# A change to a kernel

A Trainium2 kernel in Tile. Each change is traced through the code before it is run; then its result is given, and at the end why.

## The inputs

From the reference program:

~~~python
kernel_name = 'mk_cond_seq_d4_seqx_r4_36b2bd'
~~~

The reference program's inputs, by name, type and shape:

~~~text
x: float32 [64, 64, 256]
cond_256: float32 [64, 64]
L0_cond_norm_w: float32 [256, 64]
L0_cond_up_w: float32 [2048, 256]
L0_cond_down_w: float32 [256, 1024]
L1_cond_attn_gamma_w: float32 [256, 64]
L1_cond_attn_beta_w: float32 [256, 64]
L1_cond_W_q: float32 [256, 256]
L1_cond_W_k: float32 [256, 256]
L1_cond_W_v: float32 [256, 256]
L1_cond_W_o: float32 [256, 256]
L1_cond_attn_alpha_w: float32 [256, 64]
L1_cond_ffn_gamma_w: float32 [256, 64]
L1_cond_ffn_beta_w: float32 [256, 64]
L1_cond_gate_w: float32 [1024, 256]
L1_cond_hidden_w: float32 [1024, 256]
L1_cond_out_w: float32 [256, 1024]
L1_cond_out_b: float32 [256]
L1_cond_ffn_alpha_w: float32 [256, 64]
L2_cond_weight: float32 [256]
L2_cond_bias: float32 [256]
L2_cond_lin_w: float32 [256, 64]
L2_cond_lin_b: float32 [256]
L3_cond_Wd: float32 [128, 256]
L3_cond_bd: float32 [128]
L3_cond_Wu: float32 [256, 128]
L3_cond_bu: float32 [256]
L3_cond_Wdd: float32 [32768, 64]
L3_cond_bdd: float32 [32768]
L3_cond_Wdu: float32 [32768, 64]
L3_cond_bdu: float32 [32768]
~~~

## The kernel

This version passes the check below. Parts that the changes do not touch are left out, as marked.

~~~python
from contextlib import ExitStack
import concourse.bass as bass
import concourse.tile as tile
from concourse import mybir
from concourse.masks import make_identity
from concourse._compat import with_exitstack
F32 = mybir.dt.float32
F32R = mybir.dt.float32r
BF16 = mybir.dt.bfloat16
AF = mybir.ActivationFunctionType
ALU = mybir.AluOpType
AX = mybir.AxisListType
PSUM = bass.MemoryType.PSUM
DRAM = bass.MemoryType.DRAM
P = 128
NB = 64
L = 64
D = 256
NTOK = NB * L
T = 512
NBLK = NTOK // T
BB = T // L
TT = T // P
FF = 1024
BN = 128
X1 = 5
MAGIC = 12582912.0
V_NORM, V_AG, V_AB, V_AA, V_FG, V_FB, V_FA, V_LIN = range(8)
@with_exitstack
def tile_kernel(ctx: ExitStack, tc, xT, x, condT, cw, upT, downT, qkvT, woT, ghT, outT_w,
                vecs, rows, g1, g2, gb, out):
    nc = tc.nc
    const = ctx.enter_context(tc.tile_pool(name="const", bufs=1))
    wts = ctx.enter_context(tc.tile_pool(name="wts", bufs=1))
    main = ctx.enter_context(tc.tile_pool(name="main", bufs=1))
    dram = ctx.enter_context(tc.tile_pool(name="dram", bufs=1, space=DRAM))
    x1d = dram.tile([NTOK, D], F32, name="x1d")
    x2d = dram.tile([NTOK, D], F32, name="x2d")
    alphad = dram.tile([3, NB, D], F32, name="alphad")
    s1d = dram.tile([2, NB, 128, BN], F32, name="s1d")
    s2d = dram.tile([2, NB, 64, D], F32, name="s2d")
    pools = {}
    side = ExitStack()
    pools["kv"] = side.enter_context(tc.tile_pool(name="kv", bufs=1, side="right"))
    phase = ExitStack()
    pools["a"] = phase.enter_context(tc.tile_pool(name="a", bufs=1))
    pools["ps"] = phase.enter_context(tc.tile_pool(name="psa", bufs=1, space=PSUM))
    pools["tags"] = dict(mm=8)
    uid = [0]
    def bank(tag):
        uid[0] += 1
        tags = pools["tags"]
        if tag not in tags:
            tag = "mm"
        return pools["ps"].tile([P, 512], F32, tag=tag, bufs=tags[tag], name=f"{tag}_{uid[0]}")
    def banks(tag, n):
        uid[0] += 1
        return pools["ps"].tile([P, n, 512], F32, tag=tag, bufs=pools["tags"][tag], name=f"{tag}_{uid[0]}")
    def block(name):
        return main.tile([P, TT, D], F32, tag="x1", bufs=X1, name=name)
    def tok(ap, i):
        return ap[i * T:(i + 1) * T, :].rearrange("(t p) d -> p t d", p=P)
    def mm3(out, l, r, first, last):
        nc.tensor.matmul(out, lhsT=l[0], rhs=r[0], start=first, stop=False)
        nc.tensor.matmul(out, lhsT=l[0], rhs=r[1], start=False, stop=False)
        nc.tensor.matmul(out, lhsT=l[1], rhs=r[0], start=False, stop=last)
    def b3(ap):
        return ap.rearrange("p (b l) -> p b l", l=L)
    ordered = ExitStack()
    ordered.enter_context(tc.manual_schedule(engines={mybir.EngineType.PE, mybir.EngineType.Activation, mybir.EngineType.DVE, mybir.EngineType.Pool}))
    ident = const.tile([P, P], F32, name="ident")
    make_identity(nc, ident)
    nhalf = const.tile([P, TT], F32, name="nhalf")
    nc.gpsimd.memset(nhalf, -0.5)
    ct = const.tile([P, NB], F32, name="ct")
    cwn = main.tile([64, D], F32, tag="st", bufs=2, name="cwn")
    nc.sync.dma_start(out=ct[0:64], in_=condT)
    nc.scalar.dma_start(out=cwn, in_=cw[:, V_NORM, :])
    gl = pools["a"].tile([P, NB], F32, name="gl")
    cv = const.tile([P, 8, 2, NB], F32, name="cv")
    vc = const.tile([P, 7, 2], F32, name="vc")
    w2 = const.tile([P, 2], F32, name="w2")
    par = const.tile([P, 2], F32, name="par")
    def bc(v, c, i):
        return cv[:, v, c, i * BB:(i + 1) * BB].unsqueeze(2).broadcast_to([P, BB, L])
    def cond_vector(cwv, pb, o=0):
        for c in range(2):
            nc.tensor.matmul(pb[:, o + c * NB:o + (c + 1) * NB], lhsT=cwv[:, c * P:(c + 1) * P], rhs=ct[0:64],
                             start=True, stop=True)
        return pb[:, o:o + 2 * NB].rearrange("p (c b) -> p c b", c=2)
    def cond_norm():
        nc.vector.tensor_scalar(cv[:, V_NORM], cond_vector(cwn, bank("mm")), 1.0, None, ALU.add)
    crest = {}
    def cond_load():
        nc.sync.dma_start(out=vc, in_=vecs)
        bo = crest["bo"] = main.tile([NB, D], F32, tag="xg", bufs=2, name="bo")
        nc.sync.dma_start(out=bo, in_=rows[0:1, :].broadcast_to([NB, D]))
        for v0 in (1, 5):
            n = min(4, 8 - v0)
            cwt = crest[v0] = main.tile([64, 4, D], F32, tag="x1", bufs=X1, name=f"cwt{v0}")
            nc.sync.dma_start(out=cwt[:, :n], in_=cw[:, v0:v0 + n, :])
    def cond_rest():
        part = const.tile([P, 1], mybir.dt.int32, name="part")
        nc.gpsimd.iota(part, pattern=[[0, 1]], base=0, channel_multiplier=1)
        pbit = const.tile([P, 1], mybir.dt.int32, name="pbit")
        nc.vector.tensor_scalar(pbit, part, 16, None, ALU.bitwise_and)
        pf = const.tile([P, 1], F32, name="pf")
        nc.vector.tensor_copy(pf, pbit)
        nc.vector.tensor_scalar(par[:, 1:2], pf, 1.0 / 16.0, None, ALU.mult)
        nc.vector.tensor_scalar(par[:, 0:1], pf, -1.0 / 16.0, 1.0, ALU.mult, ALU.add)
        nc.vector.tensor_tensor(w2, vc[:, 1, :], vc[:, 1, :], ALU.mult)
        bo = crest["bo"]
        al = main.tile([NB, 3, D], F32, tag="xn", bufs=1, name="al")
        pbs = [bank("mm") for _ in range(3)]
        for v0 in (1, 5):
            for v in range(v0, min(v0 + 4, 8)):
                cond_vector(crest[v0][:, v - v0], pbs[v0 // 5], 2 * NB * (v - v0))
        for i, v in enumerate((V_AA, V_FA)):
            nc.tensor.matmul(pbs[2][:NB, i * D:(i + 1) * D], lhsT=ct[0:64], rhs=crest[1 + 4 * i][:, v - 1 - 4 * i],
                             start=True, stop=True)
        src = [pb.rearrange("p (v c b) -> p v c b", c=2, b=NB) for pb in pbs]
        nc.vector.tensor_copy(cv[:, 1:5], src[0])
        nc.vector.tensor_copy(cv[:, 5:7], src[1][:, 0:2])
        nc.vector.tensor_copy(al[:, 0:2], pbs[2][:NB].rearrange("b (i d) -> b i d", i=2))
        th = main.tile([P, 2, NB], F32, tag="st", bufs=2, name="th")
        for c in range(2):
            nc.scalar.activation(th[:, c], src[1][:, 2, c], AF.Tanh, bias=vc[:, 3, c:c + 1])
        nc.vector.tensor_tensor(al[:, 2], al[:, 1], bo, ALU.mult)
        nc.gpsimd.dma_start(out=alphad.rearrange("v b d -> b v d"), in_=al)
        for c in range(2):
            nc.vector.tensor_scalar(th[:, c], th[:, c], vc[:, 2, c:c + 1], vc[:, 1, c:c + 1], ALU.add, ALU.mult)
            nc.vector.tensor_scalar(cv[:, V_LIN, c], th[:, c], vc[:, 2, c:c + 1], None, ALU.add)
    class Splitter:
        def __init__(self, eng, *jobs):
            self.eng = eng
            self.todo = [(hi, lo, src.rearrange("(c p) n -> p c n", p=P), c, slice(j, j + step))
                         for hi, lo, src, kc, n, step in jobs for c in range(kc) for j in range(0, n, step)]
            self.there = []
        def load(self):
            if self.todo:
                hi, lo, v, c, js = self.todo.pop(0)
                uid[0] += 1
                st = main.tile([P, 512], F32, tag="st", bufs=2, name=f"st{uid[0]}")[:, :js.stop - js.start]
                nc.sync.dma_start(out=st, in_=v[:, c, js])
                self.there.append((hi[:, c, js], lo[:, c, js], st))
        def turn(self):
            if self.there:
                hi, lo, st = self.there.pop(0)
                nc.scalar.copy(hi, st)
                self.eng.tensor_tensor(lo, st, hi.bitcast(F32), ALU.subtract)
            self.load()
    def two(pool, name, kc, n):
        return [pool.tile([P, kc, n], F32R, name=f"{name}{k}") for k in range(2)]
    qkv = two(wts, "qkv", 2, 3 * D)
    wo = two(wts, "wo", 2, D)
    def rsqrt(ss, scale, eps, name, n=TT):
        ms = main.tile([P, TT], F32, tag="ms", bufs=2, name=f"ms_{name}")
        nc.gpsimd.tensor_scalar(ms[:, :n], ss, scale, eps, ALU.mult, ALU.add)
        rs = main.tile([P, TT], F32, tag="rs", bufs=2, name=f"rs_{name}")
        nc.gpsimd.tensor_tensor(rs[:, :n], ms[:, :n], nhalf[:, :n], ALU.pow)
        return rs
    def rms(xb, name):
        ss = main.tile([P, TT], F32, tag="ss", bufs=2, name=f"ss{name}")
        for t in range(TT):
            junk = main.tile([P, D], F32, tag="junk", bufs=1, name=f"junk{name}_{t}")
            nc.scalar.activation(junk, xb[:, t], AF.Square, accum_out=ss[:, t:t + 1])
        return rsqrt(ss, 1.0 / D, 1e-6, name)
    def parts(name):
        return [main.tile([P, 2, T], F32R, tag=k, bufs=2, name=f"{k}{name}") for k in ("xh", "xl")]
    def split(hl, c, xs, eng=None):
        nc.scalar.copy(hl[0][:, c], xs)
        (eng or nc.vector).tensor_tensor(hl[1][:, c], xs, hl[0][:, c].bitcast(F32), ALU.subtract)
    def norm_tm(xb, rs, name, scalar=False):
        xn = main.tile([P, TT, D], F32, tag="xn", bufs=1, name=f"xn{name}")
        for t in range(TT):
            if scalar:
                nc.scalar.activation(xn[:, t], xb[:, t], AF.Copy, scale=rs[:, t:t + 1])
            else:
                nc.vector.tensor_scalar(xn[:, t], xb[:, t], rs[:, t:t + 1], None, ALU.mult)
        return xn, parts(name)
    def norm_turn(xn, hl, i, c, vg, vb):
        pt = bank("mm")
        for t in range(TT):
            nc.tensor.transpose(pt[:, t * P:(t + 1) * P], xn[:, t, c * P:(c + 1) * P], ident)
        uid[0] += 1
        xg = main.tile([P, T], F32, tag="xg", bufs=2, name=f"xg{uid[0]}")
        nc.vector.tensor_tensor(b3(xg), b3(pt), bc(vg, c, i), ALU.mult)
        nc.gpsimd.tensor_tensor(b3(xg), b3(xg), bc(vb, c, i), ALU.add)
        return lambda: split(hl, c, xg, nc.gpsimd)
    def norm_fm(*args):
        norm_turn(*args)()
    def load_rows(which, tag, i):
        at = pools["bc"].tile([P, TT, D], F32, tag=tag, bufs=1, name=f"rows{which}_{i}")
        for h in range(2):
            src = alphad[which, i * BB:(i + 1) * BB, :].rearrange("(t h) d -> h t d", h=2)[h:h + 1]
            nc.sync.dma_start(out=at[h * 64:(h + 1) * 64], in_=src.broadcast_to([64, TT, D]))
        return at
    GC = 512
    gen_left = [(g, sd, k) for g, sd in ((g1, s1d), (g2, s2d)) for k in range(16384 // (2 * GC))]
    gen_loaded, gen_made = [], []
    def gen_load():
        if gen_left:
            g, sd, k = gen_left.pop(0)
            ks = slice(k * 2 * GC, (k + 1) * 2 * GC)
            uid[0] += 1
            gt = pools["a"].tile([P, 2 * GC], F32, tag="gt", bufs=4, name=f"gt{uid[0]}")
            nc.sync.dma_start(out=gt, in_=g[:, ks])
            gen_loaded.append((gt, sd.rearrange("s b x y -> b s (x y)")[:, :, ks]))
    def gen_make():
        if gen_loaded:
            gt, dst = gen_loaded.pop(0)
            pb = [bank("gen") for _ in range(2)]
            for s, c in ((0, 0), (1, 1), (0, 1), (1, 0)):
                h = slice(s * 64, (s + 1) * 64)
                nc.tensor.matmul(pb[s][c * 64:(c + 1) * 64], lhsT=gl[h], rhs=gt[h, c * GC:(c + 1) * GC],
                                 start=True, stop=True, tile_position=(64 * s, 64 * c))
            gen_made.append((pb, dst))
    def gen_store():
        if gen_made:
            pb, dst = gen_made.pop(0)
            uid[0] += 1
            stg = pools["a"].tile([P, 2, GC], F32, tag="stg", bufs=2, name=f"stg{uid[0]}")
            for s in range(2):
                nc.scalar.copy(stg[:, s], pb[s])
            for c in range(2):
                nc.gpsimd.dma_start(out=dst[:, :, c * GC:(c + 1) * GC], in_=stg[c * 64:(c + 1) * 64])
    def l0(hooks):
        pool = pools["a"]
        up = two(pool, "up", 2, 2 * FF)
        wq = pool.tile([P, 8, D], BF16, name="wq")
        sa = const.tile([P, 2], F32, name="sa")
        sb = const.tile([P, 4], F32, name="sb")
        wm = sb[:, 1:2]
        blk, til = {}, {}
        ups = {}
        def load_up(j, *queues):
            js = slice(j * 512, (j + 1) * 512)
            ups[j] = main.tile([P, 2, 512], F32, tag="x1", bufs=X1, name=f"upst{j}")
            n = 2 // len(queues)
            for k, queue in enumerate(queues):
                cs = slice(k * n, (k + 1) * n)
                queue.dma_start(out=ups[j][:, cs], in_=upT.rearrange("(c p) n -> p c n", p=P)[:, cs, js])
        def half_hi(j, c):
            nc.scalar.copy(up[0][:, c, j * 512:(j + 1) * 512], ups[j][:, c])
        def half_lo(j, c):
            js = slice(j * 512, (j + 1) * 512)
            nc.vector.tensor_tensor(up[1][:, c, js], ups[j][:, c], up[0][:, c, js].bitcast(F32), ALU.subtract)
        def ternary_load():
            wd = pools["kv"].tile([P, 8, D], F32, tag="kb", bufs=2, name="wd")
            til["wd"] = [wd[:, 4 * j:4 * j + 4] for j in range(2)]
            for j in range(2):
                nc.sync.dma_start(out=til["wd"][j], in_=downT.rearrange("(f p) d -> p f d", p=P)[:, 4 * j:4 * j + 4, :])
        def ternary():
            for j in range(2):
                wj = main.tile([P, 4, D], F32, tag="xn", bufs=1, name=f"wj{j}")
                nc.scalar.activation(wj, til["wd"][j], AF.Abs, accum_out=sa[:, j:j + 1])
        def ternary_rest():
            wd, ones = til.pop("wd"), til.pop("ones")
            nc.vector.tensor_tensor(sb[:, 0:1], sa[:, 0:1], sa[:, 1:2], ALU.add)
            pb = bank("mm")
            nc.tensor.matmul(pb[:, 0:1], lhsT=ones, rhs=sb[:, 0:1], start=True, stop=True)
            nc.vector.tensor_scalar(sb[:, 1:2], pb[:, 0:1], 1.0 / (FF * D), 1e-5, ALU.mult, ALU.max)
            nc.vector.reciprocal(sb[:, 2:3], sb[:, 1:2])
            for j in range(2):
                wj = main.tile([P, 4, D], F32, tag="xn", bufs=1, name=f"wk{j}")
                nc.vector.tensor_scalar(wj, wd[j], sb[:, 2:3], MAGIC, ALU.mult, ALU.add)
                nc.vector.tensor_scalar(wj, wj, -MAGIC, 1.0, ALU.add, ALU.min)
                nc.vector.tensor_scalar(wq[:, 4 * j:4 * j + 4, :], wj, -1.0, None, ALU.max)
        def prep_load(i):
            xf = pool.tile([P, 2, T], F32, tag="xf", bufs=1, name=f"xf{i}")
            src = xT.rearrange("(c p) t -> p c t", p=P)[:, :, i * T:(i + 1) * T]
            if i == 0:
                for c in range(2):
                    nc.sync.dma_start(out=xf[:, c], in_=src[:, c])
                load_up(0, nc.sync, nc.scalar)
            else:
                nc.sync.dma_start(out=xf, in_=src)
            xt = block(f"xt{i}")
            nc.sync.dma_start(out=xt, in_=tok(x, i))
            blk[i] = [xt, xf, parts(f"l0_{i}"), None]
        def prep_parts(i):
            xf, hl = blk[i][1:3]
            xss = []
            for c in range(2):
                xs = main.tile([P, T], F32, tag="xg", bufs=2, name=f"xs{i}_{c}")
                nc.vector.tensor_tensor(b3(xs), b3(xf[:, c]), bc(V_NORM, c, i), ALU.mult)
                xss.append(xs)
            for c in range(2):
                yield
                split(hl, c, xss[c])
        def prep_scale(i):
            blk[i][1] = rms(blk[i][0], f"l0_{i}")
        def first(tiles):
            for n in tiles:
                til[n] = pool.tile([P, FF], F32, tag="h", bufs=2, name=f"h{n}")
                til[n, 0] = bank("up"), bank("up")
            for k, off in enumerate((FF, 0)):
                o = slice(off, off + 512)
                for c in range(2):
                    for n in tiles:
                        xh, xl = blk[n // TT][2]
                        ts = slice(n % TT * P, (n % TT + 1) * P)
                        mm3(til[n, 0][k], (xh[:, c, ts], xl[:, c, ts]), (up[0][:, c, o], up[1][:, c, o]), c == 0, c == 1)
        def upper(n, ch, part=None):
            i, t = divmod(n, TT)
            xt, rs, (xh, xl), _ = blk[i]
            ts = slice(t * P, (t + 1) * P)
            if ch == 0 and part is None:
                til[n] = pool.tile([P, FF], F32, tag="h", bufs=2, name=f"h{n}")
            h = til[n]
            if part is None:
                til[n, ch] = pg, pv = bank("up"), bank("up")
                for dst, off in ((pg, FF), (pv, 0)):
                    o = slice(off + ch * 512, off + (ch + 1) * 512)
                    for c in range(2):
                        mm3(dst, (xh[:, c, ts], xl[:, c, ts]), (up[0][:, c, o], up[1][:, c, o]), c == 0, c == 1)
            pg, pv = til.pop((n, ch))
            g = pool.tile([P, 512], F32, tag="g", bufs=2, name=f"g{n}_{ch}")
            nc.scalar.activation(g, pg, AF.Gelu, scale=rs[:, t:t + 1])
            nc.vector.scalar_tensor_tensor(h[:, ch * 512:(ch + 1) * 512], pv, rs[:, t:t + 1], g,
                                           ALU.mult, ALU.mult)
        def quant(n):
            h = til[n]
            am = pool.tile([P, 4], F32, tag="am", bufs=4, name=f"am{n}")
            nc.vector.tensor_reduce(am[:, 0:1], h, AX.X, ALU.max, apply_absolute_value=True)
            nc.vector.tensor_scalar(am[:, 1:2], am[:, 0:1], 1e-5, 1.0 / 127.0, ALU.max, ALU.mult)
            nc.vector.reciprocal(am[:, 2:3], am[:, 1:2])
            nc.vector.tensor_scalar(h, h, am[:, 2:3], MAGIC, ALU.mult, ALU.add)
            q = pool.tile([P, FF], BF16, tag="q", bufs=2, name=f"q{n}")
            nc.vector.tensor_scalar(q, h, -MAGIC, 127.0, ALU.add, ALU.min)
            qt = pool.tile([P, 8, P], BF16, tag="qt", bufs=3, name=f"qt{n}")
            nc.sync.dma_start_transpose(out=qt, in_=q)
            til[n] = (am, qt)
        def lower(n):
            i, t = divmod(n, TT)
            am, qt = til.pop(n)
            if t == 0:
                blk[i][3] = block(f"x1_{i}")
            xt, x1 = blk[i][0], blk[i][3]
            nc.vector.tensor_scalar(am[:, 3:4], am[:, 1:2], wm, None, ALU.mult)
            py = bank("mm")
            for f in range(8):
                nc.tensor.matmul(py[:, :D], lhsT=qt[:, f, :], rhs=wq[:, f, :], start=f == 0, stop=f == 7)
            nc.vector.scalar_tensor_tensor(x1[:, t], py[:, :D], am[:, 3:4], xt[:, t], ALU.mult, ALU.add)
            if t == TT - 1:
                nc.gpsimd.dma_start(out=tok(x1d, i), in_=x1)
                del blk[i]
        def warm(n):
            pb = bank("mm")
            for _ in range(n):
                nc.tensor.transpose(pb[:, :P], ident, ident)
        load_up(2, nc.scalar, nc.scalar)
        prep_load(0)
        nc.sync.dma_start(out=ct[64:128], in_=condT)
        load_up(3, nc.sync)
        gen_load()
        load_up(1, nc.sync)
        gen_load()
        til["ones"] = pool.tile([P, P], F32, name="ones")
        nc.scalar.activation(sa, nhalf[:, 0:2], AF.Gelu)
        nc.gpsimd.memset(til["ones"], 1.0)
        warm(12)
        half_hi(2, 0)
        cond_norm()
        warm(8)
        for c, _ in enumerate(prep_parts(0)):
            if c == 0:
                half_lo(2, 0)
            else:
                half_hi(2, 1)
        half_lo(2, 1)
# ... lines 372 to 374 left out
        prep_scale(0)
        first((0, 1))
        nc.vector.tensor_scalar(gl, ct, 0.1, None, ALU.mult)
        gen_make()
        gen_make()
        for j in (3, 1):
            for c in range(2):
                half_hi(j, c)
                half_lo(j, c)
        upper(0, 0, "rest")
        upper(1, 0, "rest")
        gen_store()
        gen_store()
        gen_load()
        gen_load()
        N = NBLK * TT
        for n in range(N + 2):
            if n < N:
                if n > 1:
                    upper(n, 0)
                if n % 2 == 0 and n > 0:
                    gen_make()
                    gen_make()
                    gen_load()
                    gen_load()
                    gen_store()
                    gen_store()
                upper(n, 1)
                if n == 0:
# ... lines 404 to 406 left out
                if n == 2:
                    ternary_rest()
                if n % TT == 0 and n // TT + 1 < NBLK:
                    prep_load(n // TT + 1)
                if n % TT == 1 and n // TT + 1 < NBLK:
                    for _ in prep_parts(n // TT + 1):
                        pass
                if n % TT == 2 and n // TT + 1 < NBLK:
                    prep_scale(n // TT + 1)
            if n == N - 1:
                quant(n)
            for hook in hooks.get(n, ()):
                hook()
            if n < N - 1:
                quant(n)
            if n == 3:
                lower(0)
            if n >= 3:
                lower(n - 2)
    ablk, units = {}, {}
    def a_start(i):
        a_load(i)
        a_begin(i)
        a_scale(i)
    def a_load(i):
        x1 = block(f"ax1_{i}")
        nc.sync.dma_start(out=x1, in_=tok(x1d, i))
        ablk[i] = dict(x1=x1)
    def a_begin(i):
        ablk[i]["rs"] = rms(ablk[i]["x1"], f"a{i}")
    def a_scale(i):
        ablk[i]["n"] = norm_tm(ablk[i]["x1"], ablk[i]["rs"], f"a{i}")
    def a_norm(i, c):
        norm_fm(*ablk[i]["n"], i, c, V_AG, V_AB)
    def a_val(i, tp):
        kv, vx = pools["kv"], pools["vx"]
        xh, xl = ablk[i]["n"][1]
        pv = bank("mm")
# ... lines 445 to 454 left out
        vb = kv.tile([P, TT, 2, 8, 32], F32, tag="vb", bufs=2, name=f"vb{i}")
# ... lines 456 to 459 left out
        ablk[i]["qf"] = kv.tile([P, 2, T], F32, tag="qf", bufs=2, name=f"qf{i}")
        ablk[i]["kb"] = kv.tile([P, 2, BB, 2, L], F32, tag="kb", bufs=2, name=f"kb{i}")
    def a_qk(i, m, which):
        xh, xl = ablk[i]["n"][1]
        dst = bank("mm")
        o = slice(which * D + m * P, which * D + (m + 1) * P)
        for c in range(2):
            mm3(dst, (qkv[0][:, c, o], qkv[1][:, c, o]), (xh[:, c], xl[:, c]), c == 0, c == 1)
        if which == 0:
            nc.scalar.copy(ablk[i]["qf"][:, m], dst)
        else:
            for e in range(2):
                nc.scalar.activation(ablk[i]["kb"][:, m, :, e, :], b3(dst), AF.Copy, scale=par[:, e:e + 1])
    def a_ahead(i, k):
        [lambda: a_norm(i, 0), lambda: a_norm(i, 1), lambda: a_val(i, 0), lambda: a_val(i, 1),
         lambda: a_qk(i, 0, 1), lambda: a_qk(i, 0, 0), lambda: a_qk(i, 1, 1), lambda: a_qk(i, 1, 0)][k]()
    def a_score(w):
        i, tp = w // 2, w % 2
        pool = pools["b"]
        qf, kb = ablk[i]["qf"], ablk[i]["kb"]
# ... lines 480 to 490 left out
        units[w] = dict(pS=pS, ex=[], pts=[], mx=pool.tile([P, 2, 32], F32, tag="mx", bufs=2, name=f"mx{w}"))
    def a_shift(w, e):
        pool, U = pools["b"], units[w]
        sv = U["pS"][:, 2 * e:2 * e + 2].rearrange("p j (a l) -> p (j a) l", l=L)
        ms = U["mx"][:, 0, 16 * e:16 * e + 16]
        nc.vector.tensor_reduce(ms, sv, AX.X, ALU.max)
        ex = pool.tile([P, 16, L], F32, tag="ex2", bufs=2, name=f"ex{w}_{e}")
        nc.vector.tensor_tensor(ex, sv, ms.unsqueeze(2).broadcast_to([P, 16, L]), ALU.subtract)
        U["ex"].append(ex)
    def a_exp(w, e):
        ex = units[w]["ex"][e]
        nc.scalar.activation(ex, ex, AF.Exp, scale=0.25)
    def a_sum(w, e):
        pool, U = pools["b"], units[w]
        nc.vector.tensor_reduce(U["mx"][:, 1, 16 * e:16 * e + 16], U["ex"][e], AX.X, ALU.add)
    def a_recip(w):
        pool, U = pools["b"], units[w]
        rz = U["rz"] = pool.tile([P, 4, 4, 2], F32, tag="rz", bufs=2, name=f"rz{w}")
        nc.vector.reciprocal(rz, U["mx"][:, 1].rearrange("p (j a h) -> p a j h", j=4, h=2))
    def a_rows(w):
        rp = units[w]["rp"] = pools["b"].tile([P, 32, 16], F32, tag="rp", bufs=1, name=f"rp{w}")
        nc.scalar.copy(rp, units[w]["rz"].rearrange("p a j h -> p (a j h)").unsqueeze(2).broadcast_to([P, 32, 16]))
    def a_turn(w, e):
        U = units[w]
        pv = U["ex"][e].rearrange("p (b h) l -> p b (h l)", h=2)
        pt = pools["b"].tile([P, 2, 512], F32, tag="pts", bufs=2, name=f"pts{w}_{e}")
# ... lines 517 to 525 left out
    def a_weigh(w):
        i, tp = w // 2, w % 2
        pool = pools["b"]
        U = units.pop(w)
# ... lines 530 to 539 left out
        of = pool.tile([P, 512], F32, tag="of", bufs=1, name=f"of{w}")
# ... lines 541 to 546 left out
    def a_parts(w):
        pool = pools["b"]
        of = units.pop((w, "f"))
        oh = pool.tile([P, 512], F32R, tag="oh", bufs=3, name=f"oh{w}")
        ol = pool.tile([P, 512], F32R, tag="ol", bufs=3, name=f"ol{w}")
        nc.scalar.copy(oh, of)
        (nc.vector if w == 2 * NBLK - 1 else nc.gpsimd).tensor_tensor(ol, of, oh.bitcast(F32), ALU.subtract)
        units[w, "o"] = (oh, ol)
# ... lines 555 to 559 left out
        x1, at, x2 = ablk[i]["x1"], ablk[i]["at"], ablk[i]["x2"]
        py = bank("mm")
# ... lines 562 to 565 left out
        dst = x2[:, 2 * tp:2 * tp + 2]
# ... lines 567 to 572 left out
    def f_start(i):
        f_load(i)
        f_begin(i)
        f_scale(i)
    def f_load(i):
        x2 = block(f"fx2_{i}")
        nc.sync.dma_start(out=x2, in_=tok(x2d, i))
        fblk[i] = dict(x2=x2)
    def f_begin(i):
        fblk[i]["rs"] = rms(fblk[i]["x2"], f"f{i}")
    def f_scale(i):
        fblk[i]["n"] = norm_tm(fblk[i]["x2"], fblk[i]["rs"], f"f{i}", i > 0)
    def f_norm(i, c):
        norm_fm(*fblk[i]["n"], i, c, V_FG, V_FB)
    def f_rows(i):
        fblk[i]["at"] = load_rows(1, "alpha", i)
        fblk[i]["ab"] = load_rows(2, "ab", i)
    def f_base(i):
        x2, ab = fblk[i]["x2"], fblk[i]["ab"]
        for tp in range(TT // 2):
            s = slice(2 * tp, 2 * tp + 2)
            nc.gpsimd.tensor_tensor(x2[:, s], x2[:, s], ab[:, s], ALU.add)
    def f_products(n):
        i, f = divmod(n, 8)
        gh = pools["gh"]
        xh, xl = fblk[i]["n"][1]
        pg, pv = bank("gh"), bank("gh")
        for dst, off in ((pg, 0), (pv, FF)):
            o = slice(off + f * P, off + (f + 1) * P)
            for c in range(2):
                mm3(dst, (gh[0][:, c, o], gh[1][:, c, o]), (xh[:, c], xl[:, c]), c == 0, c == 1)
        return pg, pv
    def f_inner(n):
        pg, pv = f_products(n)
        sg = main.tile([P, T], F32, tag="st", bufs=2, name=f"sg{n}")
        nc.scalar.activation(sg, pg, AF.Silu)
        nc.vector.tensor_tensor(sg, pv, sg, ALU.mult)
        return sg
    def f_keep(n):
        pg, pv = f_products(n)
        nc.scalar.copy(room[n][:, 0], pg)
        nc.vector.tensor_copy(room[n][:, 1], pv)
    def f_silu(n):
        nc.scalar.activation(room[n][:, 0], room[n][:, 0], AF.Silu)
    def f_kept(n):
        g, v = room[n][:, 0], room[n][:, 1]
        nc.vector.tensor_tensor(g, v, g, ALU.mult)
        return g
    def f_parts(n, sg):
        pool = pools["b"]
        h_hi = pool.tile([P, T], F32R, tag="oh", bufs=3, name=f"hhi{n}")
        h_lo = pool.tile([P, T], F32R, tag="ol", bufs=3, name=f"hlo{n}")
        nc.scalar.copy(h_hi, sg)
        nc.vector.tensor_tensor(h_lo, sg, h_hi.bitcast(F32), ALU.subtract)
        fun[n] = (h_hi, h_lo)
    def f_outer(n, tiles=range(TT)):
        i, f = divmod(n, 8)
        h_hi, h_lo = fun[n]
        wout = pools["wout"]
        if f == 0:
            fblk[i]["acc"] = [bank("acc") for _ in range(2)]
        acc = fblk[i]["acc"]
        for t in tiles:
            ts = slice(t * P, (t + 1) * P)
            mm3(acc[t // 2][:, (t % 2) * D:(t % 2 + 1) * D], (h_hi[:, ts], h_lo[:, ts]),
                (wout[0][:, f], wout[1][:, f]), f == 0 and t % 2 == 0, f == 7 and t % 2 == 1)
    def f_scaled(i, k):
        B = fblk[i]
        if k == 0:
            B["x3"] = block(f"x3_{i}")
            B["st"] = pools["c"].tile([P, TT, 6], F32, tag="bst", bufs=2, name=f"bst{i}")
            B["mv"] = pools["c"].tile([P, TT, 2], F32, tag="bmv", bufs=2, name=f"bmv{i}")
        s = slice(2 * k, 2 * k + 2)
        nc.vector.tensor_tensor(B["x3"][:, s], B["acc"][k].rearrange("p (t d) -> p t d", d=D), B["at"][:, s], ALU.mult)
    def f_added(i, k):
        B = fblk[i]
        s = slice(2 * k, 2 * k + 2)
        nc.vector.tensor_tensor(B["x3"][:, s], B["x3"][:, s], B["x2"][:, s], ALU.add)
    def f_stats(i, k):
        B = fblk[i]
        for t in (2 * k, 2 * k + 1):
            nc.vector.bn_stats(B["st"][:, t], B["x3"][:, t])
            nc.vector.bn_aggr(B["mv"][:, t], B["st"][:, t])
    def f_center(i, tiles, rs):
        B, n, t0 = fblk[i], len(tiles), tiles[0]
        nm = pools["c"].tile([P, TT], F32, tag="nm", bufs=2, name=f"nm{i}_{t0}")
        nc.vector.scalar_tensor_tensor(nm[:, :n], B["mv"][:, t0:t0 + n, 0], -1.0, rs[:, :n], ALU.mult, ALU.mult)
        for k, t in enumerate(tiles):
            nc.scalar.activation(B["x3"][:, t], B["x3"][:, t], AF.Identity, bias=nm[:, k:k + 1], scale=rs[:, k:k + 1])
    def f_weights(i):
        pool = pools["c"]
        B = fblk[i]
        B["wd"], B["wu"] = [], []
        for k in range(2):
            bs = slice(i * BB + 4 * k, i * BB + 4 * k + 4)
            wd = pool.tile([P, 4, 2, BN], F32, tag="wd", bufs=4, name=f"wd{i}_{k}")
            for c in range(2):
                nc.sync.dma_start(out=wd[:, :, c, :], in_=s1d[c, bs].rearrange("b d n -> d b n"))
            wu = pool.tile([P, 4, D], F32, tag="wu", bufs=4, name=f"wu{i}_{k}")
            for s in range(2):
                nc.sync.dma_start(out=wu[s * 64:(s + 1) * 64], in_=s2d[s, bs].rearrange("b n d -> n b d"))
            B["wd"].append(wd)
            B["wu"].append(wu)
    def f_common(i, which, k):
        w = fblk[i][which][k]
        if which == "wd":
            w = w.rearrange("p b c n -> p b (c n)")
        row = pools["bias"][:, int(which == "wu")]
        for h in range(2):
            nc.gpsimd.tensor_tensor(w[:, 2 * h:2 * h + 2], w[:, 2 * h:2 * h + 2],
                                    row.unsqueeze(1).broadcast_to([P, 2, D]), ALU.add)
    def f_adapt(i, c):
        B = fblk[i]
        if c == 0:
            B["x4"] = pools["c"].tile([P, 2, T], F32, tag="x4", bufs=2, name=f"x4_{i}")
        pt = bank("mm")
        for t in range(TT):
            nc.tensor.transpose(pt[:, t * P:(t + 1) * P], B["x3"][:, t, c * P:(c + 1) * P], ident)
        nc.vector.scalar_tensor_tensor(b3(B["x4"][:, c]), b3(pt), w2[:, c:c + 1], bc(V_LIN, c, i),
                                       ALU.mult, ALU.add)
    def f_turn(i, k):
        B = fblk[i]
        if k == 0:
            B["x4"] = pools["c"].tile([P, 2, T], F32, tag="x4", bufs=2, name=f"x4_{i}")
# ... lines 697 to 701 left out
        H = T // 2
        for c in range(2):
            nc.vector.scalar_tensor_tensor(
                b3(B["x4"][:, c, k * H:(k + 1) * H]), b3(pt[:, c * H:(c + 1) * H]), w2[:, c:c + 1],
                cv[:, V_LIN, c, i * BB + 4 * k:i * BB + 4 * k + 4].unsqueeze(2).broadcast_to([P, 4, L]),
                ALU.mult, ALU.add)
    def f_down(i, half=None):
        B = fblk[i]
        if half in (None, 0):
            B["dn"] = pools["c"].tile([P, T], F32, tag="dn", bufs=1, name=f"dn{i}")
        b0, b1 = (0, BB) if half is None else (half * BB // 2, (half + 1) * BB // 2)
        pd = bank("mm" if half is None else "acc")
        for b in range(b0, b1):
            for c in range(2):
                for s in range(2):
                    nc.tensor.matmul(pd[s * 64:(s + 1) * 64, (b - b0) * L:(b - b0 + 1) * L],
                                     lhsT=B["wd"][b // 4][:, b % 4, c, s * 64:(s + 1) * 64],
                                     rhs=B["x4"][:, c, b * L:(b + 1) * L], start=c == 0, stop=c == 1,
                                     tile_position=(0, 64 * s))
        nc.scalar.activation(B["dn"][:, b0 * L:b1 * L], pd[:, :(b1 - b0) * L], AF.Relu, bias=vc[:, 5, 0:1])
    def f_up_products(i, half=None):
        B = fblk[i]
        b0, b1 = (0, BB) if half is None else (half * BB // 2, (half + 1) * BB // 2)
        pus = []
        for c in range(2):
            pu = bank("mm" if half is None else "gh")
            for b in range(b0, b1):
                for s in range(2):
                    o = c * P + s * 64
                    nc.tensor.matmul(pu[s * 64:(s + 1) * 64, (b - b0) * L:(b - b0 + 1) * L],
                                     lhsT=B["wu"][b // 4][:, b % 4, o:o + 64],
                                     rhs=B["dn"][:, b * L:(b + 1) * L], start=True, stop=True,
                                     tile_position=(0, 64 * s))
            pus.append(pu)
        return pus
    def f_up_store(i, pus, half=None):
        B = fblk[i]
        if half in (None, 0):
            B["yo"] = pools["c"].tile([P, 2, T], F32, tag="yo", bufs=1, name=f"yo{i}") if i + 1 < NBLK else \
                main.tile([P, 2, T], F32, tag="xn", bufs=1, name=f"yo{i}")
        yo, n = B["yo"], T if half is None else T // 2
        o = 0 if half is None else half * n
        for c in range(2):
            nc.vector.scalar_tensor_tensor(yo[:, c, o:o + n], pus[c][:, :n], vc[:, 4, c:c + 1], B["x4"][:, c, o:o + n],
                                           ALU.add, ALU.add)
            nc.sync.dma_start(out=out[c * P:(c + 1) * P, i * T + o:i * T + o + n], in_=yo[:, c, o:o + n])
    def f_last(i):
        B = fblk[i]
        def outer(k):
            for n in (8 * i + 6, 8 * i + 7):
                f_outer(n, range(2 * k, 2 * k + 2))
        def root(k):
            return rsqrt(B["mv"][:, 2 * k:2 * k + 2, 1], 1.0, 1e-5, f"ln{i}_{k}", 2)
# ... lines 755 to 766 left out
        pus = f_up_products(i - 1)
# ... lines 768 to 775 left out
    vx = pools["vx"] = pools["kv"].tile([P, TT, 2, 8, 32], F32, name="vx")
# ... lines 777 to 783 left out
    def turn_ahead(c):
        turned.append(norm_turn(*ablk[1]["n"], 1, c, V_AG, V_AB))
# ... lines 786 to 796 left out
    fw = ctx.enter_context(tc.tile_pool(name="fw", bufs=1, reuse_waits="tile"))
    pools["b"] = pools["bc"] = ctx.enter_context(tc.tile_pool(name="b", bufs=1, reuse_waits="tile"))
    phase = ExitStack()
    pools["ps"] = phase.enter_context(tc.tile_pool(name="psb", bufs=1, space=PSUM, reuse_waits="tile"))
# ... lines 801 to 805 left out
    N = NBLK * 8
    W = 2 * NBLK
    def rooms():
        kv = pools["kv"]
        k0 = kv.tile([P, 2, 2, T], F32, tag="kb", bufs=2, name="keep0")
        k1 = kv.tile([P, 2, T], F32, tag="qf", bufs=2, name="keep1")
        return [k0[:, 0], k0[:, 1], k1]
    def a_norm_turn(i, c):
        if i < NBLK:
            return norm_turn(*ablk[i]["n"], i, c, V_AG, V_AB)
        return norm_turn(*fblk[0]["n"], 0, c, V_FG, V_FB)
# ... lines 817 to 872 left out
    pools["ps"] = ctx.enter_context(tc.tile_pool(name="psc", bufs=1, space=PSUM, reuse_waits="tile"))
# ... lines 874 to 898 left out
    pools["c"] = ctx.enter_context(tc.tile_pool(name="c", bufs=1, side="right", reuse_waits="tile"))
    bias = pools["bias"] = pools["c"].tile([P, 2, D], F32, name="bias")
    gbt = pools["c"].tile([P, 4, D], F32, tag="yo", bufs=1, name="gbt")
    nc.sync.dma_start(out=gbt, in_=gb)
    late = []
    for n in range(5, N):
        i, f = divmod(n, 8)
        ahead = 0 < i < NBLK - 1
        for rest in late:
            rest()
        late = []
        if i > 0 and f == 2:
            f_added(i - 1, 1)
            f_stats(i - 1, 1)
            rln = rsqrt(fblk[i - 1]["mv"][:, :, 1], 1.0, 1e-5, f"ln{i - 1}")
        sg = f_inner(n)
        if i > 0 and f in (4, 5):
            f_adapt(i - 1, f - 4)
        if i + 1 < NBLK and f in (5, 6):
            late = [norm_turn(*fblk[i + 1]["n"], i + 1, f - 5, V_FG, V_FB)]
        if ahead and f == 6:
            f_down(i - 1)
        if ahead and f == 7:
            pus = f_up_products(i - 1)
        f_parts(n, sg)
        f_outer(n - 2) if n > 5 else None
        if ahead and f == 7:
            f_up_store(i - 1, pus)
        if n == 6:
            for k in range(2):
                nc.vector.scalar_tensor_tensor(bias[:, k], gbt[:, 2 * k + 1], 0.1, gbt[:, 2 * k], ALU.mult, ALU.add)
        if i > 0:
            if f == 1:
# ... lines 932 to 934 left out
                f_stats(i - 1, 0)
            if f == 2:
                f_center(i - 1, range(TT), rln)
        if f == 2 and i > 0:
            f_rows(i)
            if i + 1 < NBLK:
                f_load(i + 1)
        if i > 0 and i + 1 < NBLK:
            if f == 3:
                f_begin(i + 1)
            if f == 4:
                f_scale(i + 1)
        if f == (6 if i + 1 < NBLK else 2):
            f_weights(i)
        if i + 1 < NBLK and f == 7:
            f_common(i, "wd", 0)
            f_base(i)
        if i > 0 and f == 0:
            f_common(i - 1, "wd", 1)
        if i > 0 and f in (3, 4):
            f_common(i - 1, "wu", f - 3)
        if i + 1 == NBLK:
            if f == 4:
                f_base(i)
            if f in (5, 6):
                f_common(i, "wd", f - 5)
                f_common(i, "wu", f - 5)
    f_last(NBLK - 1)
    ordered.close()
def kernel(x, cond_256, L0_cond_norm_w, L0_cond_up_w, L0_cond_down_w, L1_cond_attn_gamma_w,
# ... lines 965 to 972 left out
    def col(v):
        v = np.asarray(v)
        if v.shape[0] == P:
            return np.stack([v, v], axis=1)
        return v.reshape(2, P).T
# ... lines 978 to 985 left out
    def gmat(w, n0, n1):
        wt = np.asarray(w).reshape(n0, n1, 64).transpose(2, 1, 0).reshape(64, 2, n0 * n1 // 2)
        return wt.transpose(1, 0, 2).reshape(P, n0 * n1 // 2)
# ... lines 989 to 1002 left out
    args = {k: nc.dram_tensor(f"in_{k}", v.shape, mybir.dt.from_np(v.dtype), kind="ExternalInput").ap()
            for k, v in arrays.items()}
    args["out"] = nc.dram_tensor("out_y", (D, NTOK), F32, kind="ExternalOutput").ap()
# ... lines 1006 to 1011 left out
~~~

## The check

Each version is built for the chip and then run in the instruction-level simulator with its race detector on. The run must end, and the outputs must be finite and agree with the reference within bounds. A version can fail by a data race, a semaphore race, a deadlock, NaN or inf, wrong values, a read of memory that it has not written, or a refusal by the build. The simulator fills memory that was never written with NaN and refuses most reads of bytes that still belong to an earlier tile. Tile gives a tile its slot at its first write; tiles of one tag take their slots in the order in which the code first writes them, while other ready work may be reordered; a deadlock over slots is found when the kernel is built.

## Change 1, to the kernel above

~~~diff
--- before.py
+++ after.py
@@ -95,10 +95,9 @@
         nc.sync.dma_start(out=vc, in_=vecs)
         bo = crest["bo"] = main.tile([NB, D], F32, tag="xg", bufs=2, name="bo")
         nc.sync.dma_start(out=bo, in_=rows[0:1, :].broadcast_to([NB, D]))
-        for v0 in (1, 5):
-            n = min(4, 8 - v0)
-            cwt = crest[v0] = main.tile([64, 4, D], F32, tag="x1", bufs=X1, name=f"cwt{v0}")
-            nc.sync.dma_start(out=cwt[:, :n], in_=cw[:, v0:v0 + n, :])
+        cwt = crest["w"] = main.tile([P, 4, D], F32, tag="x1", bufs=X1, name="cwt")
+        nc.sync.dma_start(out=cwt[0:64], in_=cw[:, 1:5, :])
+        nc.sync.dma_start(out=cwt[64:128, 0:3], in_=cw[:, 5:8, :])
     def cond_rest():
         part = const.tile([P, 1], mybir.dt.int32, name="part")
         nc.gpsimd.iota(part, pattern=[[0, 1]], base=0, channel_multiplier=1)
@@ -111,17 +110,22 @@
         nc.vector.tensor_tensor(w2, vc[:, 1, :], vc[:, 1, :], ALU.mult)
         bo = crest["bo"]
         al = main.tile([NB, 3, D], F32, tag="xn", bufs=1, name="al")
-        pbs = [bank("mm") for _ in range(3)]
-        for v0 in (1, 5):
-            for v in range(v0, min(v0 + 4, 8)):
-                cond_vector(crest[v0][:, v - v0], pbs[v0 // 5], 2 * NB * (v - v0))
-        for i, v in enumerate((V_AA, V_FA)):
-            nc.tensor.matmul(pbs[2][:NB, i * D:(i + 1) * D], lhsT=ct[0:64], rhs=crest[1 + 4 * i][:, v - 1 - 4 * i],
-                             start=True, stop=True)
-        src = [pb.rearrange("p (v c b) -> p v c b", c=2, b=NB) for pb in pbs]
+        pbs = [bank("mm") for _ in range(4)]
+        cwt = crest["w"]
+        for k in range(4):
+            for c in range(2):
+                for h in range(2 if k < 3 else 1):
+                    hs = slice(64 * h, 64 * h + 64)
+                    nc.tensor.matmul(pbs[h][:, (2 * k + c) * NB:(2 * k + c + 1) * NB],
+                                     lhsT=cwt[hs, k, c * P:(c + 1) * P], rhs=ct[hs], start=True, stop=True)
+        for h, k in ((0, V_AA - 1), (1, V_FA - 5)):
+            hs = slice(64 * h, 64 * h + 64)
+            nc.tensor.matmul(pbs[2 + h][:NB, :D], lhsT=ct[hs], rhs=cwt[hs, k], start=True, stop=True)
+        src = [pb.rearrange("p (v c b) -> p v c b", c=2, b=NB) for pb in pbs[:2]]
         nc.vector.tensor_copy(cv[:, 1:5], src[0])
         nc.vector.tensor_copy(cv[:, 5:7], src[1][:, 0:2])
-        nc.vector.tensor_copy(al[:, 0:2], pbs[2][:NB].rearrange("b (i d) -> b i d", i=2))
+        for h in range(2):
+            nc.vector.tensor_copy(al[:, h], pbs[2 + h][:NB, :D])
         th = main.tile([P, 2, NB], F32, tag="st", bufs=2, name="th")
         for c in range(2):
             nc.scalar.activation(th[:, c], src[1][:, 2, c], AF.Tanh, bias=vc[:, 3, c:c + 1])
@@ -197,7 +201,7 @@
         return at
     GC = 512
     gen_left = [(g, sd, k) for g, sd in ((g1, s1d), (g2, s2d)) for k in range(16384 // (2 * GC))]
-    gen_loaded, gen_made = [], []
+    gen_loaded, gen_made, gen_staged, gen_turn = [], [], [], []
     def gen_load():
         if gen_left:
             g, sd, k = gen_left.pop(0)
@@ -215,13 +219,19 @@
                 nc.tensor.matmul(pb[s][c * 64:(c + 1) * 64], lhsT=gl[h], rhs=gt[h, c * GC:(c + 1) * GC],
                                  start=True, stop=True, tile_position=(64 * s, 64 * c))
             gen_made.append((pb, dst))
-    def gen_store():
+    def gen_stage():
         if gen_made:
             pb, dst = gen_made.pop(0)
             uid[0] += 1
-            stg = pools["a"].tile([P, 2, GC], F32, tag="stg", bufs=2, name=f"stg{uid[0]}")
+            gen_turn.append(pools["kv"] if len(gen_turn) % 2 else pools["a"])
+            stg = gen_turn[-1].tile([P, 2, GC], F32, tag="stg" if len(gen_turn) % 2 else "qf", bufs=2,
+                                    name=f"stg{uid[0]}")
             for s in range(2):
                 nc.scalar.copy(stg[:, s], pb[s])
+            gen_staged.append((stg, dst))
+    def gen_store():
+        if gen_staged:
+            stg, dst = gen_staged.pop(0)
             for c in range(2):
                 nc.gpsimd.dma_start(out=dst[:, :, c * GC:(c + 1) * GC], in_=stg[c * 64:(c + 1) * 64])
     def l0(hooks):
@@ -254,9 +264,9 @@
             for j in range(2):
                 wj = main.tile([P, 4, D], F32, tag="xn", bufs=1, name=f"wj{j}")
                 nc.scalar.activation(wj, til["wd"][j], AF.Abs, accum_out=sa[:, j:j + 1])
+            nc.vector.tensor_tensor(sb[:, 0:1], sa[:, 0:1], sa[:, 1:2], ALU.add)
         def ternary_rest():
             wd, ones = til.pop("wd"), til.pop("ones")
-            nc.vector.tensor_tensor(sb[:, 0:1], sa[:, 0:1], sa[:, 1:2], ALU.add)
             pb = bank("mm")
             nc.tensor.matmul(pb[:, 0:1], lhsT=ones, rhs=sb[:, 0:1], start=True, stop=True)
             nc.vector.tensor_scalar(sb[:, 1:2], pb[:, 0:1], 1.0 / (FF * D), 1e-5, ALU.mult, ALU.max)
@@ -321,14 +331,14 @@
                                            ALU.mult, ALU.mult)
         def quant(n):
             h = til[n]
-            am = pool.tile([P, 4], F32, tag="am", bufs=4, name=f"am{n}")
+            am = pool.tile([P, 4], F32, tag="am", bufs=5, name=f"am{n}")
             nc.vector.tensor_reduce(am[:, 0:1], h, AX.X, ALU.max, apply_absolute_value=True)
             nc.vector.tensor_scalar(am[:, 1:2], am[:, 0:1], 1e-5, 1.0 / 127.0, ALU.max, ALU.mult)
             nc.vector.reciprocal(am[:, 2:3], am[:, 1:2])
             nc.vector.tensor_scalar(h, h, am[:, 2:3], MAGIC, ALU.mult, ALU.add)
             q = pool.tile([P, FF], BF16, tag="q", bufs=2, name=f"q{n}")
             nc.vector.tensor_scalar(q, h, -MAGIC, 127.0, ALU.add, ALU.min)
-            qt = pool.tile([P, 8, P], BF16, tag="qt", bufs=3, name=f"qt{n}")
+            qt = pool.tile([P, 8, P], BF16, tag="qt", bufs=4, name=f"qt{n}")
             nc.sync.dma_start_transpose(out=qt, in_=q)
             til[n] = (am, qt)
         def lower(n):
@@ -353,9 +363,7 @@
         prep_load(0)
         nc.sync.dma_start(out=ct[64:128], in_=condT)
         load_up(3, nc.sync)
-        gen_load()
         load_up(1, nc.sync)
-        gen_load()
         til["ones"] = pool.tile([P, P], F32, name="ones")
         nc.scalar.activation(sa, nhalf[:, 0:2], AF.Gelu)
         nc.gpsimd.memset(til["ones"], 1.0)
@@ -375,29 +383,24 @@
         prep_scale(0)
         first((0, 1))
         nc.vector.tensor_scalar(gl, ct, 0.1, None, ALU.mult)
-        gen_make()
-        gen_make()
         for j in (3, 1):
             for c in range(2):
                 half_hi(j, c)
                 half_lo(j, c)
         upper(0, 0, "rest")
         upper(1, 0, "rest")
-        gen_store()
-        gen_store()
-        gen_load()
-        gen_load()
         N = NBLK * TT
+        visits = (4, 8, 11, 15, 18, 22, 25, 29)
         for n in range(N + 2):
             if n < N:
                 if n > 1:
                     upper(n, 0)
-                if n % 2 == 0 and n > 0:
-                    gen_make()
-                    gen_make()
+                if n in visits:
+                    for _ in range(4):
+                        gen_make()
+                        gen_stage()
+                for _ in range(2 if n in visits and n + 3 in visits else 1):
                     gen_load()
-                    gen_load()
-                    gen_store()
                     gen_store()
                 upper(n, 1)
                 if n == 0:
@@ -419,10 +422,9 @@
                 hook()
             if n < N - 1:
                 quant(n)
-            if n == 3:
-                lower(0)
-            if n >= 3:
-                lower(n - 2)
+            for k in range(2 if n == N else 1):
+                if n > 2:
+                    lower(n - 3 + (n > N) + k)
     ablk, units = {}, {}
     def a_start(i):
         a_load(i)
@@ -659,20 +661,21 @@
         nc.vector.scalar_tensor_tensor(nm[:, :n], B["mv"][:, t0:t0 + n, 0], -1.0, rs[:, :n], ALU.mult, ALU.mult)
         for k, t in enumerate(tiles):
             nc.scalar.activation(B["x3"][:, t], B["x3"][:, t], AF.Identity, bias=nm[:, k:k + 1], scale=rs[:, k:k + 1])
-    def f_weights(i):
+    def f_weights(i, which):
         pool = pools["c"]
         B = fblk[i]
-        B["wd"], B["wu"] = [], []
+        B[which] = []
         for k in range(2):
             bs = slice(i * BB + 4 * k, i * BB + 4 * k + 4)
-            wd = pool.tile([P, 4, 2, BN], F32, tag="wd", bufs=4, name=f"wd{i}_{k}")
-            for c in range(2):
-                nc.sync.dma_start(out=wd[:, :, c, :], in_=s1d[c, bs].rearrange("b d n -> d b n"))
-            wu = pool.tile([P, 4, D], F32, tag="wu", bufs=4, name=f"wu{i}_{k}")
-            for s in range(2):
-                nc.sync.dma_start(out=wu[s * 64:(s + 1) * 64], in_=s2d[s, bs].rearrange("b n d -> n b d"))
-            B["wd"].append(wd)
-            B["wu"].append(wu)
+            if which == "wd":
+                w = pool.tile([P, 4, 2, BN], F32, tag="wd", bufs=4, name=f"wd{i}_{k}")
+                for c in range(2):
+                    nc.sync.dma_start(out=w[:, :, c, :], in_=s1d[c, bs].rearrange("b d n -> d b n"))
+            else:
+                w = pool.tile([P, 4, D], F32, tag="wu", bufs=4, name=f"wu{i}_{k}")
+                for s in range(2):
+                    nc.sync.dma_start(out=w[s * 64:(s + 1) * 64], in_=s2d[s, bs].rearrange("b n d -> n b d"))
+            B[which].append(w)
     def f_common(i, which, k):
         w = fblk[i][which][k]
         if which == "wd":
@@ -719,12 +722,13 @@
                                      rhs=B["x4"][:, c, b * L:(b + 1) * L], start=c == 0, stop=c == 1,
                                      tile_position=(0, 64 * s))
         nc.scalar.activation(B["dn"][:, b0 * L:b1 * L], pd[:, :(b1 - b0) * L], AF.Relu, bias=vc[:, 5, 0:1])
-    def f_up_products(i, half=None):
+    def f_up_products(i, half=None, between=lambda pus: None):
         B = fblk[i]
         b0, b1 = (0, BB) if half is None else (half * BB // 2, (half + 1) * BB // 2)
         pus = []
         for c in range(2):
             pu = bank("mm" if half is None else "gh")
+            pus.append(pu)
             for b in range(b0, b1):
                 for s in range(2):
                     o = c * P + s * 64
@@ -732,16 +736,17 @@
                                      lhsT=B["wu"][b // 4][:, b % 4, o:o + 64],
                                      rhs=B["dn"][:, b * L:(b + 1) * L], start=True, stop=True,
                                      tile_position=(0, 64 * s))
-            pus.append(pu)
+            if c == 0:
+                between(pus)
         return pus
-    def f_up_store(i, pus, half=None):
+    def f_up_store(i, pus, half=None, chunks=range(2)):
         B = fblk[i]
-        if half in (None, 0):
+        if half in (None, 0) and chunks[0] == 0:
             B["yo"] = pools["c"].tile([P, 2, T], F32, tag="yo", bufs=1, name=f"yo{i}") if i + 1 < NBLK else \
                 main.tile([P, 2, T], F32, tag="xn", bufs=1, name=f"yo{i}")
         yo, n = B["yo"], T if half is None else T // 2
         o = 0 if half is None else half * n
-        for c in range(2):
+        for c in chunks:
             nc.vector.scalar_tensor_tensor(yo[:, c, o:o + n], pus[c][:, :n], vc[:, 4, c:c + 1], B["x4"][:, c, o:o + n],
                                            ALU.add, ALU.add)
             nc.sync.dma_start(out=out[c * P:(c + 1) * P, i * T + o:i * T + o + n], in_=yo[:, c, o:o + n])
@@ -903,7 +908,7 @@
     late = []
     for n in range(5, N):
         i, f = divmod(n, 8)
-        ahead = 0 < i < NBLK - 1
+        more = i + 1 < NBLK
         for rest in late:
             rest()
         late = []
@@ -914,16 +919,20 @@
         sg = f_inner(n)
         if i > 0 and f in (4, 5):
             f_adapt(i - 1, f - 4)
-        if i + 1 < NBLK and f in (5, 6):
+        if more and f in (5, 6):
             late = [norm_turn(*fblk[i + 1]["n"], i + 1, f - 5, V_FG, V_FB)]
-        if ahead and f == 6:
+        up = i - 2 if more and f == 7 else i - 2 if not more and f == 0 else -1
+        if up >= 0:
+            def between(pus):
+                f_up_store(up, pus, chunks=range(1))
+                if more:
+                    f_down(i - 1)
+            pus = f_up_products(up, between=between)
+            f_up_store(up, pus, chunks=range(1, 2))
+        elif more and i > 0 and f == 7:
             f_down(i - 1)
-        if ahead and f == 7:
-            pus = f_up_products(i - 1)
         f_parts(n, sg)
         f_outer(n - 2) if n > 5 else None
-        if ahead and f == 7:
-            f_up_store(i - 1, pus)
         if n == 6:
             for k in range(2):
                 nc.vector.scalar_tensor_tensor(bias[:, k], gbt[:, 2 * k + 1], 0.1, gbt[:, 2 * k], ALU.mult, ALU.add)
@@ -935,25 +944,27 @@
                 f_stats(i - 1, 0)
             if f == 2:
                 f_center(i - 1, range(TT), rln)
+        if i > 0 and more:
+            if f == 0:
+                f_load(i + 1)
+            if f == 1:
+                f_begin(i + 1)
+            if f == 3:
+                f_scale(i + 1)
         if f == 2 and i > 0:
             f_rows(i)
-            if i + 1 < NBLK:
-                f_load(i + 1)
-        if i > 0 and i + 1 < NBLK:
-            if f == 3:
-                f_begin(i + 1)
-            if f == 4:
-                f_scale(i + 1)
-        if f == (6 if i + 1 < NBLK else 2):
-            f_weights(i)
-        if i + 1 < NBLK and f == 7:
+        if f == (6 if more else 1):
+            f_weights(i, "wd")
+        if f == (7 if more else 1):
+            f_weights(i, "wu")
+        if more and f == 7:
             f_common(i, "wd", 0)
             f_base(i)
         if i > 0 and f == 0:
             f_common(i - 1, "wd", 1)
         if i > 0 and f in (3, 4):
             f_common(i - 1, "wu", f - 3)
-        if i + 1 == NBLK:
+        if not more:
             if f == 4:
                 f_base(i)
             if f in (5, 6):
~~~

### Trace

1. Hunks in order.
- `cond_load`: two "x1" tiles become one `cwt` [128,4,256]; partitions 64:128 take `cw[:, 5:8]`.
- `cond_rest`: four "mm" banks; matmuls from both partition halves, `ct[hs]` moving.
- `gen_store` is split into `gen_stage` (ACT copies into "stg" of pool a or "qf" of pool kv) and `gen_store` (the DMAs).
- `ternary`: the `sb[:, 0:1]` add moves earlier.
- `quant`: "am" 4 to 5, "qt" 3 to 4.
- `l0`: the gen calls before the loop go; `visits` sets make, stage, load and store; `lower` moves one trip later.
- `f_weights` is split by `which`; `f_up_products` gains `between`; `f_up_store` gains `chunks`.
- Final loop: the up product is deferred to block i-2, and `f_load`, `f_begin`, `f_scale` and the weight loads move.

2. `cond_rest`. `cwt[0:64]` holds v = 1..4 and `cwt[64:128, 0:3]` holds v = 5..7. The loop takes h = 1 only for k < 3, so the unwritten `cwt[64:128, 3]` is not read. V_AA = 3 gives k = 2 in half 0; V_FA = 6 gives k = 1 in half 1. Both are the right rows. `ct[64:128]` is written by `nc.sync.dma_start(out=ct[64:128], in_=condT)`. The call to `cond_rest` is not printed.

3. Do two row tiles write one bank? Half 0 writes `pbs[0]` and `pbs[2]`, half 1 writes `pbs[1]` and `pbs[3]`. The Trainium skill's PSUM page forbids different row tiles in one bank at once; the banks here are distinct. Columns (2k+c)·64 reach 512 for h = 0 and 384 for h = 1; `src[1]` is read only at v = 0, 1, 2. Operands at partition 64 match on both sides, which is a legal row group.

4. Tag choice in `gen_stage`. First call: the length is 0, so the pool is a; after the append the length is 1, so the tag is "stg". Second call: the pool is kv and the tag "qf". Pool and tag agree, and [P,2,512] is the "qf" shape. Four staged tiles fit in 2 + 2 slots.

5. Loads against makes. `gen_left` has 2 × 16 = 32 items, and N = 8·4 = 32. The inner range is 2 only where n and n+3 are both in `(4, 8, 11, 15, 18, 22, 25, 29)`: n = 8, 15, 22.
- n = 0..3: 4 loads; visit 4 makes 4.
- n = 4..7: 4 loads for visit 8.
- n = 8 (two), 9, 10: 4 loads for visit 11.
- The same pattern continues to n = 25..28: 4 loads for visit 29.

That makes 32 loads and 32 makes, with never more than four "gt" tiles outstanding. Each make is staged at once, so 32 items are staged.

6. Stores. Each trip of that inner range calls `gen_store()` once. At n = 0..3 `gen_staged` is empty, so nothing happens. Counting from n = 4:
- 4..7: 4
- 8 (two), 9, 10: 4
- 11..14: 4
- 15 (two), 16, 17: 4
- 18..21: 4
- 22 (two), 23, 24: 4
- 25..28: 4
- 29, 30, 31: 3, because 29 + 3 = 32 is not in `visits`

The total is 31 against 32 staged. At n = 32 and 33 the guard `if n < N:` skips the block. Is the 32nd stored elsewhere? No printed line calls `gen_store` outside this loop. In the version before, 2 + 15·2 = 32 stores were all made by printed calls, so that version needed no drain. The hooks and the lines after `l0` are not printed.

7. What the missing store leaves. The last item is `(g2, s2d, 15)`, with ks = 15360:16384 of `(x y)` where y = 256, hence x = 60..63 for both s and all 64 conditions. `f_weights(i, "wu")` reads `s2d[s, bs].rearrange("b n d -> n b d")` over all 64 n, so partitions 60..63 and 124..127 of every `wu` tile come from DRAM that no printed line wrote. That memory is NaN-filled. `f_common` adds the bias row to it, and NaN stays. `f_up_products` contracts over all 128 partitions, so every output element of each block becomes NaN.

8. Does the build object first? `s2d` is one tile with other writes, so the reads have writers to depend on. The 32nd staged tile has turn index 31 and lies in kv "qf". It is written and never read; its release depends only on its ACT writer. A later "qf" tile is therefore not blocked.

9. `lower`. n = 3 gives lower(0); n = 31 gives 28; n = 32 gives 29 and 30; n = 33 gives 33-3+1 = 31. All 32 are covered once. Before lower(n-3), "qt" holds n-3..n, four tiles in four slots, and "am" has five. For i = 1 to 6, "x1" at n = 4i holds xt of i-1, i, i+1 and x1 of i-1, and at n = 4 also `cwt`, within five.

10. `between` and `dn` (bufs=1). At i = 2, f = 7: PE runs the c = 0 products of block 0, then `f_down(1)` matmuls, then the c = 1 products. The ACT write of dn1 waits until the c = 1 products have read dn0. Do the c = 1 products wait on that ACT write? They need a "mm" bank: the first is freed by `f_up_store(up, pus, chunks=range(1))` on DVE, while `pd` holds the second. The earlier code held both `pus` in "mm" together, so at least two exist. PE advances, then ACT; there is no cycle.

11. Deferred blocks. More trips: i = 2..6 at f = 7 give up = 0..4, and i = 7 at f = 0 gives up = 5. Block 6 is left to `f_last`, which keeps `f_up_products(i - 1)`; the rest of `f_last` is partly left out. "wu" holds blocks i-2 and i-1 until the products at f = 7, and `f_weights(i, "wu")` follows in the code: four slots suffice. "wd" at f = 6 holds i-1 and i, also four. "x4" holds i-2 and i-1 in two slots; the next is first written at f = 4 of the following block.

12. Moved loads. `f_load(i+1)` at f = 0 precedes `f_begin` at f = 1 and `f_scale` at f = 3. "rs" then holds the f tile and `rln`, two slots. "x1" holds x2 of i-1, i, i+1 and x3 of i-1, within five. The `sb[:, 0:1]` add follows both `accum_out` writes of `sa` and precedes the matmul that reads it.

13. Weighing. The decisive place is step 6: 31 stores for 32 staged items, on every schedule, unless an unprinted line drains the list. No build refusal, race or deadlock was found ahead of it. The symptom expected is NaN, carried from the unwritten rows of `s2d` through `wu` into the result. Reporting it as a read of never-written memory is the second possibility; the stated behaviour is that such memory is filled with NaN, so NaN is the forecast.

Verdict before the run: it produces NaN or inf (chance of passing: 6 in 100).

### Result

The version produced NaN or inf.

~~~text
NonfiniteError: s2d_70 has 4096 nan elements, 6.25%
~~~

## Trying a fix

Steps 6 and 7 found this: the 32nd staged item is never stored. The message fits one `s2d[s, bs]` read in `f_weights`: 4·64·256 = 65536 elements, of which rows 60..63 give 4·4·256 = 4096, or 6.25%. The repair must supply that one `gen_store`.

~~~diff
--- before.py
+++ after.py
@@ -400,5 +400,5 @@
                         gen_make()
                         gen_stage()
-                for _ in range(2 if n in visits and n + 3 in visits else 1):
+                for _ in range(2 if n in visits and n + 3 in (*visits, N) else 1):
                     gen_load()
                     gen_store()
~~~

With N = 32, only n = 29 gains a second turn: its four staged items go out at 29 (two), 30 and 31, making 32 stores. The extra `gen_load` finds `gen_left` empty. Each staged tile is stored before the hooks of trip 31, so the "qf" slots come free within the loop. No tile is added. The remaining risk is a fault in the deferred up products or the left-out parts of `f_last`, hidden by the NaN; by the printed counts it looks small. Chance of passing: 88 in 100.

The patched version passed the check.

The run confirms the missing 32nd store as the fault and shows no second one behind it; the patched version was not run on a chip. The patch cures the fault: every staged item now reaches its DMA. It gives up nothing of the change: it adds one store turn, at trip 29, and so moves the last batch's stores up within trips 29 to 31. A `gen_store()` after the loop of `l0` would also supply the pop, untried here.

## Why change 1 failed

The deciding rule comes from the code: one `gen_store()` pops one entry of `gen_staged`, so, with no printed pop after the guard `if n < N:`, the pops that find entries must equal the pushes before it closes. Before the change, each trip that made two items also stored two, so `gen_made`, the list that `gen_store` then popped, was empty again in the same trip. A chip would be harmed: the up projection would contract over eight partitions of `wu` holding whatever DRAM held (not run).

The trace in hindsight. The forecast was right. Step 6 decided it, and step 7 named the rows that the message's figures confirm. Step 1 is inexact on `ct[hs]`: it is the moving operand in the loop over `k`, but the stationary `lhsT` in the two matmuls into `pbs[2 + h]`.

The spread of NaN through `wu` to every output in steps 7 and 13 is not confirmed by the run, since the message already names `s2d`.

Step 6 left the unprinted hooks and the lines after `l0` open; the result shows that nothing there stored the item in time. Steps 2, 10 and 11 rested on left-out lines: the `cond_rest` call, the "mm" count of the last PSUM pool, and `f_last`. The patched version keeps all of these and passed the check, which settles them for the simulator only.

To carry over. When a produce, stage and store queue is put on an irregular trip schedule, count the pops that find an item over every trip, including the tail after the last batch, against the pushes; calls on an empty list, as at trips 0 to 3 here, do not count. Check that no item remains when the loop's guard closes, or that later code drains it before its data is read.
